# A change to a kernel

A Trainium2 kernel in raw Bass. Each change is traced through the code before it is run; then its result is given, and at the end why.

## The inputs

From the reference program:

~~~python
kernel_name = 'mk_seq_postln_d1_jaxref_r8_44db34'
~~~

The reference program's inputs, by name, type and shape:

~~~text
L0_attn_hidden_states: float32 [2, 1024, 512]
L0_attn_up_w: float32 [128, 512]
L0_attn_gate_w: float32 [128, 512]
L0_attn_local_point: float32 [128]
L0_attn_local_approx_output: float32 [512, 128]
L0_attn_fuse_weight: float32 [512, 128, 6]
L0_attn_discount_factor: float32 [6]
L0_attn_ffn_gate_w: float32 [1248, 512]
L0_attn_ffn_up_w: float32 [1248, 512]
L0_attn_ffn_down_w: float32 [512, 1248]
L0_ffn_c1_w: float32 [16, 512]
L0_ffn_c2_w: float32 [1792, 16]
L0_ffn_w1: float32 [1792, 512]
L0_ffn_w2t: float32 [1792, 512]
~~~

## The kernel

This version passes the check below. Parts that the changes do not touch are left out, as marked.

~~~python
from contextlib import ExitStack, contextmanager
import concourse.bass as bass
from concourse import mybir
F32 = mybir.dt.float32
F16 = mybir.dt.float16
BF16 = mybir.dt.bfloat16
I32 = mybir.dt.int32
U8 = mybir.dt.uint8
ALU = mybir.AluOpType
ACT = mybir.ActivationFunctionType
AX = mybir.AxisListType
P = 128
TOKENS, H, S, G = 2048, 512, 128, 6
F1, F2, RANK, SPARSITY = 1248, 1792, 16, 32
THD, EPS = 2.5, 1e-5
KC = H // P
GT = 512
GROUPS = TOKENS // GT
TPG = GT // P
C1 = -(-F1 // P)
C2 = F2 // P
U1, U2 = C1 // 2, C2 // 2
BLOCKS = F2 // SPARSITY
COPIES = P // RANK
PICK_COLS = 448
PICKS = F2 // PICK_COLS
PB = PICK_COLS // SPARSITY
BPC = P // SPARSITY
W2_SLOT, W1_SLOT = 2 * H, 3 * H
W2_SHIFT = 2 * W2_SLOT
W2_AT = 0
AUX_AT = W2_AT + C2 * W2_SLOT
AUX_WORDS = 2048
W1_AT = AUX_AT + AUX_WORDS
BIG_WORDS = W1_AT + C1 * W1_SLOT
TERMS = G + 1
RING = 3
XT_AT = W2_AT
FUSE_AT = XT_AT + 2 * KC * GT
UG_AT = FUSE_AT + (TERMS + 1) * H
TERM_AT = UG_AT + KC * 2 * S
UNUSED_AT = TERM_AT + TERMS * GT
assert UNUSED_AT + TPG * H <= W1_AT - W1_SLOT
# ... lines 44 to 53 stand in the diff
    def did(self, instruction):
        instruction.then_inc(self.sem, 1)
        self.n += 1
    def settle(self):
        self.engine.wait_ge(self.sem, self.base + self.n)
    @contextmanager
    def loop(self, start, end, per):
# ... lines 61 to 66 left out
def program(nc, x, x_t, ug_t, point, discount, fuse_t, w1_all, c1_rep, c2_rep, w2_all, consts, out):
    ctx = ExitStack()
    with ctx:
        def sb(name, shape, dt):
            return ctx.enter_context(nc.sbuf_tensor(name, shape, dt))
        def sem(name):
            return ctx.enter_context(nc.semaphore(name))
        big = sb("big", [P, 2 * BIG_WORDS], F16)
        big16, big32 = big[:, :], big[:, :].bitcast(F32)
        rows = sb("rows", [P, GROUPS * TPG, H], F32)
        xs = sb("xs", [P, GROUPS * 2 * KC * GT], F16)
        work = sb("work", [P, 2 * 3072], F16)
        work32 = work[:, :].bitcast(F32)
        c2_stack = sb("c2_stack", [P, F2], BF16)
        c1_parts = sb("c1_parts", [P, 2 * KC * P], F16)
# ... lines 82 to 95 stand in the diff
        x_exp, x_scale, x_inv = sc[:, 16:20], sc[:, 20:24], sc[:, 24:28]
        w_max, w_exp, w_scale, w_inv = sc[:, 28:30], sc[:, 30:32], sc[:, 32:34], sc[:, 34:36]
        gate_out, up_out, down_out = sc[:, 36:40], sc[:, 40:44], sc[:, 44:48]
        w1_part_max = sc[:, 36:42]
        spare, hid_out = sc[:, 48:52], sc[:, 52:53]
        factor = sc[:, 53:53 + G]
        c1_part, c1_spare, c1_exp, c1_scale, c1_inv = [sc[:, i:i + 1] for i in range(59, 64)]
# ... lines 103 to 110 left out
        def words(at, n):
            return big32[:, at:at + n]
# ... lines 113 to 115 left out
        def fuse_part(m, part):
            at = 2 * (FUSE_AT + m * H) + part * H
            return big16[:, at:at + H]
        def term_part(m, part, a=0, n=GT):
            at = 2 * (TERM_AT + m * GT) + part * GT + a
# ... lines 121 to 125 left out
        def w1_part(s, k, part):
            at = 2 * W1_AT + k * 2 * H + part * H
            return lambda a, n: big16[:, bass.ds(s * (2 * W1_SLOT) + (at + a), n)]
        def w2_part(c, k, part):
            at = 2 * W2_AT + k * 2 * H + part * H
            return lambda a, n: big16[:, bass.ds(c * (2 * W2_SLOT) + (at + a), n)]
        def x_part16(g, part, kc, a=0, n=GT):
            return xs[:, bass.ds(g * (2 * KC * GT) + ((part * KC + kc) * GT + a), n)]
        act32 = [work32[:, j * GT:(j + 1) * GT] for j in range(2)]
        def act_part(pair, j, part, a=0, n=GT):
            return work[:, bass.ds((pair % 2) * (4 * GT) + (4 * GT + (2 * j + part) * GT + a), n)]
# ... lines 137 to 140 left out
        c2_round = spare_x(GROUPS - 1, 2 * KC * P, F2).bitcast(BF16)
        a32 = AUX_AT
        x1_part = [big16[:, 2 * a32 + i * H:2 * a32 + (i + 1) * H] for i in range(2)]
        a16 = 2 * (a32 + H)
        z_rest = words(a32 + H, P)
        z_hi = big16[:, a16 + 256:a16 + 384].bitcast(BF16)
        z_mid = big16[:, a16 + 384:a16 + 512].bitcast(BF16)
        z_stack = big16[:, a16 + 512:a16 + 640].bitcast(BF16)
# ... lines 149 to 158 stand in the diff
        acc = [bank(f"acc{t}") for t in range(TPG)]
        pick_bank = [pick_a, pick_b]
        fuse_in = [sem(f"fuse_in{i}") for i in range(3)]
        vectors_in, const_in, small_in, c2_in = [sem(n) for n in ("vectors_in", "const_in", "small_in", "c2_in")]
        ug_in = [sem(f"ug_in{kc}") for kc in range(KC)]
        xt_in = [[sem(f"xt_in{g}_{kc}") for kc in range(KC)] for g in range(GROUPS)]
        rows_in = [sem(f"rows_in{g}") for g in range(GROUPS)]
# ... lines 166 to 171 stand in the diff
        x1t_ready, z_ready, score_ready = sem("x1t_ready"), sem("z_ready"), sem("score_ready")
        hid_ready, sparse_ready = sem("hid_ready"), sem("sparse_ready")
        factor_ready, fuse_hi, u_copied, xhi_ready = sem("factor_ready"), sem("fuse_hi"), sem("u_copied"), sem("xhi_ready")
        term_hi, c2_cast = sem("term_hi"), sem("c2_cast")
        point_negated = sem("point_negated")
        sum_copied = sem("sum_copied")
        silu_ready, act_hi = sem("silu_ready"), sem("act_hi")
        w1_hi, w2_hi = sem("w1_hi"), sem("w2_hi")
        x1_hi, x1t_copied, c1_hi = sem("x1_hi"), sem("x1t_copied"), sem("c1_hi")
        act_lo, peak_ready, term_lo = sem("act_lo"), sem("peak_ready"), sem("term_lo")
        fuse_lo = sem("fuse_lo")
        vstep = sem("vstep")
        delta_ready, terms_ready, banks_added = sem("delta_ready"), sem("terms_ready"), sem("banks_added")
        term_scaled, fuse_scaled, c2_rest = sem("term_scaled"), sem("fuse_scaled"), sem("c2_rest")
        max_part, x_scaled, w_scaled, xlo_ready = sem("max_part"), sem("x_scaled"), sem("w_scaled"), sem("xlo_ready")
        w1_lo, w2_lo, swiglu_ready = sem("w1_lo"), sem("w2_lo"), sem("swiglu_ready")
# ... lines 188 to 194 stand in the diff
        W2_PIECES = ((2, 5), (5, 8), (8, 12), (0, 2), (12, C2))
        W2_PLAN = (0, 1, 3, 4, 9, 10, 12, 13, C2)
        N1 = GROUPS * C1
        def added(phase, g, t):
            return TPG * (1 + GROUPS * phase) + TPG * g + (t + 1)
        act_passed, vector_passed, tensor_passed = sem("act_passed"), sem("vector_passed"), sem("tensor_passed")
        FUSE_LOADS = ((0, 3), (3, 6), (6, TERMS))
# ... lines 202 to 205 left out
        def apart(engine, passed):
            engine.sem_inc(passed, 1)
        block = ctx.enter_context(nc.Block())
        @block.sync
        def _(sp):
            for kc in range(KC):
                sp.dma_start(ug[:, kc * 2 * S:(kc + 1) * 2 * S], ug_t[:, kc * 2 * S:(kc + 1) * 2 * S]).then_inc(ug_in[kc], 16)
                sp.dma_start(xt[0][:, kc * GT:(kc + 1) * GT], x_t[:, kc, 0:GT]).then_inc(xt_in[0][kc], 16)
            def load_xt(g):
                for kc in range(KC):
                    sp.dma_start(xt[g % 2][:, kc * GT:(kc + 1) * GT], x_t[:, kc, g * GT:(g + 1) * GT]).then_inc(xt_in[g][kc], 16)
            for dst, src in ((point_sb[:, :], point), (disc_sb[:, :], discount)):
                sp.dma_start(dst, src).then_inc(vectors_in, 16)
            for i, (m0, m1) in enumerate(FUSE_LOADS):
                sp.dma_start(words(FUSE_AT + (m0 + 1) * H, (m1 - m0) * H), fuse_t[:, m0 * H:m1 * H]).then_inc(fuse_in[i], 16)
            sp.dma_start(const_sb[:, :], consts).then_inc(const_in, 16)
            load_xt(1)
            sp.dma_start(c1_raw, c1_rep).then_inc(small_in, 16)
            sp.dma_start(c2_raw, c2_rep).then_inc(c2_in, 16)
            half = C1 // 2 * W1_SLOT
            def load_w1(i):
                sp.dma_start(w1_raw[:, i * half:(i + 1) * half], w1_all[:, i * half:(i + 1) * half]).then_inc(w1_in[i], 16)
            load_w1(0)
            for g in (2, 3):
                sp.wait_ge(delta_pre_ready, g - 1)
                sp.wait_ge(xlo_ready, g - 1)
                load_xt(g)
            load_w1(1)
            sp.wait_ge(taylor_ready, GROUPS * TPG)
            for i, (c0, c1) in enumerate(W2_PIECES):
                if c0 == 0:
                    sp.wait_ge(xlo_ready, GROUPS)
# ... lines 238 to 247 stand in the diff
                sp.dma_start(out[tile * P:(tile + 1) * P, :], rows[:, tile, :]).then_inc(out_done, 16)
# ... lines 249 to 260 stand in the diff
                    if free is not None:
                        pe.wait_ge(banks_added, free(t))
                    if t == 0 or free is not None:
                        apart(pe, tensor_passed)
                    for ap, wp in ((0, 0), (0, 1), (1, 0)):
                        mm = nc.tensor.matmul(acc[t][:, :], act_part(pair, j, ap, t * P, P), weights(wp)(0, H),
                                              start=(first and ap == wp), stop=(last and ap == 1))
                    if done is not None:
                        mm.then_inc(done, 1)
            ug_v = ug.rearrange("p (k s) -> p k s", k=KC)
            def peaks(i, parts, dst):
# ... lines 272 to 274 left out
                for c, part in enumerate(parts):
                    mm = nc.tensor.matmul(dst[:, c * P:(c + 1) * P], part.broadcast_to([P, P]), ident32, start=True, stop=True)
                mm.then_inc(peak_ready, 1)
# ... lines 278 to 289 left out
            def up_and_delta(g):
# ... lines 291 to 293 left out
                for i, (dst, col, done) in enumerate(products if g != 2 else products[::-1]):
# ... lines 295 to 300 left out
                    for kc in range(KC):
                        if g == 0 and col == 0:
                            pe.wait_ge(ug_in[kc], 16)
                        if i == 0:
                            pe.wait_ge(xt_in[g][kc], 16)
                        mm = nc.tensor.matmul(dst[:, :], ug_v[:, kc, col:col + S], xt[g % 2][:, kc * GT:(kc + 1) * GT],
                                              start=(kc == 0), stop=(kc == KC - 1))
                    mm.then_inc(done, 1)
# ... lines 309 to 311 left out
            def taylor(g):
                for m in range(TERMS):
# ... lines 314 to 316 left out
                    for t in range(TPG):
                        if m == 0 and g:
                            pe.wait_ge(sum_copied, (g - 1) * TPG + t + 1)
                        for tp, fp in ((0, 0), (0, 1), (1, 0)):
                            mm = nc.tensor.matmul(acc[t][:, :], term_part(m, tp, t * P, P), fuse_part(m, fp),
                                                  start=(m == 0 and tp == fp), stop=(m == G and tp == 1))
                        if m == G:
                            mm.then_inc(taylor_ready, 1)
                    if m < G:
                        mm.then_inc(term_used, 1)
# ... lines 327 to 332 left out
            def transposes(tile, dst, free):
                pe.wait_ge(x1_lo, tile + 1)
                pe.wait_ge(score_used, free)
                for part in range(2):
                    for kc in range(KC):
                        mm = nc.tensor.transpose(dst[:, :].bitcast(F16)[:, part * H + kc * P:part * H + (kc + 1) * P],
                                                 x1_part[part][:, kc * P:(kc + 1) * P], ident16[:, :])
                mm.then_inc(x1t_ready, 1)
            def z_product(tile, g, t, dst, free):
                pe.wait_ge(score_used, free)
                pe.wait_ge(x1t_copied, tile + 1)
                for kc in range(KC):
                    for wp, xp in ((0, 0), (0, 1), (1, 0)):
                        mm = nc.tensor.matmul(dst[:, 0:P], c1_parts[:, (wp * KC + kc) * P:(wp * KC + kc + 1) * P],
# ... lines 347 to 354 stand in the diff
                for j in range(2):
                    n = g * C1 + u * 2 + j
                    s = (C1 - 1 - j) - u * 2
                    if not (start and j == 0):
                        pe.wait_ge(silu_ready, n)
                    if converted:
                        pe.wait_ge(w1_lo, 3 * n + 1)
                    split_product(pa, lambda part: w1_part(s, 0, part), g).then_inc(gate_ready, 1)
                    if after_gate is not None and j == 0:
                        after_gate()
                    if tile is not None:
                        if j == 1:
                            pe.wait_ge(score_used, tile * PICKS + (PICKS + 1))
# ... lines 368 to 372 left out
                    split_product(pb, lambda part: w1_part(s, 1, part), g).then_inc(up_ready, 1)
                    if tile is not None:
                        if j == 1:
                            pe.wait_ge(score_used, tile * PICKS + (PICKS + 2))
                        scores(tile, 2 * j + 1, pick_b)
            def down(g, u, kind, tile=None):
                before = g * U1 + u - 1
                for j in range(2):
                    m = before * 2 + j
                    slot = (C1 - 1 - j) - (u - 1) * 2 if kind != "last" else 1 - j
                    pe.wait_ge(act_lo, m + 1)
                    first, last = kind == "first" and j == 0, kind == "last" and j == 1
# ... lines 385 to 412 left out
            pe.wait_ge(c2_stacked, 1)
# ... lines 414 to 421 left out
            def second2(g, u, kind, after_first):
                before = g * U2 + u - 1
                for j in range(2):
                    c = (u - 1) * 2 + j if kind != "last" else C2 - 2 + j
                    pe.wait_ge(act_lo, N1 + before * 2 + j + 1)
                    first, last = kind == "first" and j == 0, kind == "last" and j == 1
                    second_product(before + GROUPS * U1, j, lambda part: w2_part(c, 1, part), first, last,
                                   done=sparse_ready if last else None,
# ... lines 430 to 450 stand in the diff
                    for j in range(2):
                        pe.wait_ge(act_lo, before * 2 + j + 1)
                        second_product(before, j, lambda part: w1_part(1 - j, 2, part), False, j == 1,
                                       done=down_ready if j else None)
                        if j == 0:
                            after_third()
                    return
                second2(g, u, kind, after_third)
            pe.wait_ge(w2_lo, 2 * C2 + 4)
            pe.wait_ge(silu_ready, N1)
            pe.wait_ge(swiglu_ready, N1)
            def none():
                pass
            def s(tile, k):
                def go():
                    if k >= 2:
                        pe.wait_ge(score_used, tile * PICKS + (PICKS + k - 1))
# ... lines 468 to 476 left out
            with pe.Fori(0, 2) as g:
                for i in range(2):
                    tile = g * 2 + ((GROUPS - 1) * TPG + i)
                    if i == 0:
                        unit2(g, 1, none, none, none, "first")
                        unit2(g, 2, lambda: transposes(tile, pick_a, tile * PICKS + 3), z2(tile), s(tile, 0), "middle")
                    else:
                        unit2(g, 5, z2(tile), none, s(tile, 0), "middle")
                    unit2(g, 3 * i + 3, s(tile, 1), none, s(tile, 2), "middle")
                    if i == 0:
                        unit2(g, 4, s(tile, 3), none, none, "middle")
# ... lines 488 to 495 stand in the diff
                    unit2(3, 0, none, none, none, "last")
            before = GROUPS * U2 - 1
            pe.wait_ge(act_lo, N1 + before * 2 + 2)
            for t in range(TPG):
                for j in range(2):
                    for ap, wp in ((0, 0), (0, 1), (1, 0)):
                        mm = nc.tensor.matmul(acc[t][:, :], act_part(before + GROUPS * U1, j, ap, t * P, P),
                                              w2_part(C2 - 2 + j, 1, wp)(0, H), start=False, stop=(j == 1 and ap == 1))
                mm.then_inc(sparse_ready, 1)
        @block.scalar
        def _(act):
            act.wait_ge(vectors_in, 16 * 2)
            act.activation(factor, disc_sb[:, :], ACT.Exp, scale=-1.0).then_inc(factor_ready, 1)
            def fuse_high(m):
                if m:
                    act.wait_ge(fuse_lo, m)
                act.activation(fuse_part(m, 0), fuse_raw[m], ACT.Copy, scale=fuse_scale[:, m:m + 1]).then_inc(fuse_hi, 1)
            def x_hi(g, i):
                act.wait_ge(x_scaled, g + 1)
                act.activation(xs[:, bass.ds(g * (2 * KC * GT), KC * GT)], xt[i], ACT.Copy,
                               scale=x_scale[:, bass.ds(g, 1)]).then_inc(xhi_ready, 1)
# ... lines 517 to 524 left out
            def copy_sums(g):
                for t in range(TPG):
                    act.wait_ge(taylor_ready, g * TPG + t + 1)
                    act.activation(rows[:, g * TPG + t, :], acc[t][:, :], ACT.Copy, scale=t_inv[:, g:g + 1]).then_inc(sum_copied, 1)
            def terms_high(g):
# ... lines 530 to 533 left out
                act.activation(term[g * TERMS % RING], u_bank(g)[:, :], ACT.Copy, scale=t_in[:, g:g + 1]).then_inc(u_copied, 1)
                for m in range(TERMS):
# ... lines 536 to 556 left out
                    if g == 3 and m == 4:
                        act.wait_ge(c2_stacked, 1)
# ... lines 559 to 561 left out
            def w1_high(d0, d1):
                for d in range(d0, d1):
                    s = C1 - 1 - d
                    for k in range(3):
                        if d:
                            act.wait_ge(w1_lo, 3 * (d - 1) + k + 1)
                        act.activation(w1_part(s, k, 0)(0, H), w1_raw[:, s * W1_SLOT + k * H:s * W1_SLOT + (k + 1) * H],
                                       ACT.Copy, scale=w_scale[:, 0:1]).then_inc(w1_hi, 1)
# ... lines 570 to 588 left out
            def swiglu(g, u, start=False, tile=None, slots=None):
                pair = g * U1 + u
                for j in range(2):
                    n = g * C1 + u * 2 + j
                    act.wait_ge(gate_ready, n + 1)
                    if not start:
                        act.wait_ge(act_lo, n - 1)
                    apart(act, act_passed)
                    act.activation(act32[j], pa[:, :], ACT.Silu, scale=gate_out[:, bass.ds(g, 1)]).then_inc(silu_ready, 1)
# ... lines 598 to 601 left out
                    act.activation(act_part(pair, j, 0), act32[j], ACT.Copy).then_inc(act_hi, 1)
# ... lines 603 to 609 left out
            def x1_high(tile):
                act.wait_ge(x1_ready, tile + 1)
                apart(act, act_passed)
                act.activation(x1_part[0], rows[:, bass.ds(tile, 1), :].rearrange("p a m -> p (a m)"), ACT.Copy,
                               scale=X1_SCALE).then_inc(x1_hi, 1)
            def x1t_copy(g, t, src):
                act.wait_ge(x1t_ready, g * TPG + (t + 1))
                apart(act, act_passed)
                dst = xs[:, bass.ds(g * (2 * KC * GT), 2 * KC * GT)].rearrange("p (k t) -> p k t", k=2 * KC)
                act.activation(dst[:, :, bass.ds(t * P, P)], src[:, :].bitcast(F16).rearrange("p (k t) -> p k t", k=2 * KC),
                               ACT.Copy).then_inc(x1t_copied, 1)
            def w2_high(c0, c1):
                act.wait_ge(w_scaled, 2)
                with act.Fori(c0, c1) as c:
                    for k in range(2):
                        act.wait_ge(w2_lo, c * 2 + (k + 1))
                        apart(act, act_passed)
                        act.activation(w2_part(c, k, 0)(0, H), big32[:, bass.ds(c * W2_SLOT + (W2_AT + W2_SHIFT + k * H), H)],
                                       ACT.Copy, scale=w_scale[:, 1:2]).then_inc(w2_hi, 1)
# ... lines 629 to 645 left out
            act.wait_ge(w2_lo, 2 * C2 + 4)
            with act.Fori(1, GROUPS - 1) as g:
                with act.Fori(1, U1) as u:
                    swiglu(g, u, tile=g * TPG + u - (TPG + 1))
                swiglu(g + 1, 0)
            with act.Fori(1, U1) as u:
                swiglu(GROUPS - 1, u, tile=u + (GROUPS - 1) * TPG - (TPG + 1))
# ... lines 653 to 664 stand in the diff
                    x1_high(high + (GROUPS - 1) * TPG)
            with act.Fori(0, 2) as g:
                hidden(g, 0)
                hidden(g, 1, high=g * 2)
                hidden(g, 2, copy=g * 2)
                hidden(g, 3)
                hidden(g, 4, high=g * 2 + 1)
                x1t_copy(GROUPS - 1, g * 2 + 1, pick_a)
                hidden(g, 5)
                hidden(g, 6)
            with act.Fori(2, GROUPS) as g:
                with act.Fori(0, U2) as u:
                    hidden(g, u)
        @block.gpsimd
        def _(pool):
            def low(pair, j, n):
                pool.wait_ge(act_hi, n + 1)
                nc.gpsimd.tensor_tensor(act_part(pair, j, 1), act32[j], act_part(pair, j, 0), ALU.subtract).then_inc(act_lo, 1)
# ... lines 683 to 703 left out
        def _(dve):
            v = nc.vector
            steps = Steps(dve, vstep)
            step, settle = steps.did, steps.settle
            dve.sem_inc(banks_added, TPG * (1 + GROUPS))
            dve.sem_inc(score_used, PICKS)
            dve.sem_inc(w2_lo, 4)
            def power_scales(m, e, s, inv, signal):
# ... lines 712 to 717 left out
                v.tensor_scalar(s, e, -1.0, float((254 + TOP) << 23), ALU.mult, ALU.add).then_inc(signal, 1)
            def take_tile(tile, t, scalar):
                r = rows[:, bass.ds(tile, 1), :].rearrange("p a m -> p (a m)")
                v.scalar_tensor_tensor(out=r, in0=acc[t][:, :], scalar=scalar, in1=r,
                                       op0=ALU.mult, op1=ALU.add).then_inc(banks_added, 1)
# ... lines 723 to 730 left out
            def rest_c2():
                dve.wait_ge(c2_cast, 1)
                v.scalar_tensor_tensor(out=c2_raw, in0=c2_round, scalar=c2_later, in1=c2_raw,
                                       op0=ALU.mult, op1=ALU.add).then_inc(c2_rest, 1)
            def stack_c2():
                dve.wait_ge(c2_cast, 2)
                v.scalar_tensor_tensor(out=c2_stack[:, :], in0=c2_round, scalar=c2_last, in1=c2_raw,
                                       op0=ALU.mult, op1=ALU.add).then_inc(c2_stacked, 1)
            def w1_max(i):
                dve.wait_ge(w1_in[i // 3], 16)
                at = (i // 3 * 5 + i % 3 * 2) * W1_SLOT
# ... lines 742 to 903 left out
            v.tensor_reduce(w_part[:, 0:1], w1_part_max, axis=AX.X, op=ALU.max).then_inc(max_part, 1)
# ... lines 905 to 907 left out
            def swiglu(g, u, j):
                n = g * C1 + u * 2 + j
                dve.wait_ge(up_ready, n + 1)
                dve.wait_ge(silu_ready, n + 1)
                v.scalar_tensor_tensor(out=act32[j], in0=pb[:, :], scalar=up_out[:, bass.ds(g, 1)], in1=act32[j],
                                       op0=ALU.mult, op1=ALU.mult).then_inc(swiglu_ready, 1)
# ... lines 914 to 919 left out
            def moments(g, phase, tiles=range(TPG)):
                for t in tiles:
                    dve.wait_ge(banks_added, added(phase, g, t))
                    apart(dve, vector_passed)
                    step(v.bn_stats(stats[:, t, :], row(g, t)))
                settle()
                apart(dve, vector_passed)
                for t in tiles:
                    step(v.bn_aggr(mv[:, t, :], stats[:, t, :]))
            def normalise(g, signal, tiles=range(TPG)):
                at = slice(tiles[0], tiles[-1] + 1)
                ve_, y_, ya_ = ve[:, at], y[:, at], ya[:, at]
                settle()
                step(v.tensor_scalar(ve_, mv[:, at, 1], EPS, None, ALU.add))
                settle()
                step(v.tensor_scalar(ya_.bitcast(I32), ve_.bitcast(I32), 1, None, ALU.logical_shift_right))
                settle()
                step(v.tensor_scalar(y_.bitcast(I32), ya_.bitcast(I32), -1.0, float(0x5F3759DF), ALU.mult, ALU.add))
                settle()
                for _ in range(NEWTON):
                    step(v.scalar_tensor_tensor(out=ya_, in0=y_, scalar=-0.5, in1=y_, op0=ALU.mult, op1=ALU.mult))
                    settle()
                    step(v.tensor_tensor(ya_, ya_, ve_, ALU.mult))
                    settle()
                    step(v.scalar_tensor_tensor(out=y_, in0=ya_, scalar=1.5, in1=y_, op0=ALU.add, op1=ALU.mult))
                    settle()
                for t in tiles:
                    v.tensor_scalar(row(g, t), row(g, t), mv[:, t, 0:1], y[:, t:t + 1],
                                    ALU.subtract, ALU.mult).then_inc(signal, 1)
            NEWTON = 3
            NORM_STEPS = 2 * TPG + 3 + 3 * NEWTON
            def x1_low(tile):
                dve.wait_ge(x1_hi, tile + 1)
                v.scalar_tensor_tensor(out=x1_part[1], in0=rows[:, bass.ds(tile, 1), :].rearrange("p a m -> p (a m)"),
                                       scalar=X1_SCALE, in1=x1_part[0], op0=ALU.mult, op1=ALU.subtract).then_inc(x1_lo, 1)
            def stack_z(tile, src):
                dve.wait_ge(z_ready, tile + 1)
                z = src[:, 0:P]
                step(v.tensor_copy(z_hi, z))
                settle()
                step(v.scalar_tensor_tensor(out=z_rest, in0=z_hi, scalar=z_later, in1=z, op0=ALU.mult, op1=ALU.add))
                settle()
                step(v.tensor_copy(z_mid, z_rest))
# ... lines 963 to 968 stand in the diff
                b = k % 2
                s = src[:, 0:PICK_COLS].rearrange("p (b j) -> p b j", j=SPARSITY)
                h = hit[b].rearrange("p (b j) -> p b j", j=SPARSITY)
                r = rank[b].rearrange("p (b j) -> p b j", j=SPARSITY)
                dve.wait_ge(score_ready, q + 1)
                step(v.tensor_reduce(block_max[b], s, axis=AX.X, op=ALU.max))
                settle()
                v.tensor_tensor(h, s, block_max[b].unsqueeze(2).broadcast_to([P, PB, SPARSITY]), ALU.is_equal).then_inc(score_used, 1)
# ... lines 977 to 984 stand in the diff
                    for k in range(2):
                        dve.wait_ge(w2_hi, c * 2 + (k + 1))
                        v.scalar_tensor_tensor(out=w2_part(c, k, 1)(0, H), in0=big32[:, bass.ds(c * W2_SLOT + (W2_AT + W2_SHIFT + k * H), H)],
                                               scalar=w_scale[:, 1:2], in1=w2_part(c, k, 0)(0, H),
                                               op0=ALU.mult, op1=ALU.subtract).then_inc(w2_lo, 1)
            def w2_max(i):
# ... lines 991 to 994 left out
            def w2_peak():
                settle()
                v.tensor_reduce(w_part[:, 2:3], w2_part_max, axis=AX.X, op=ALU.max).then_inc(max_part, 1)
# ... lines 998 to 1004 left out
            for u in range(U1):
                for j in range(2):
# ... lines 1007 to 1026 left out
                        w2_max(3)
                        w2_max(4)
                        w2_peak()
                    if u == U1 - 1:
                        w2_low(W2_PLAN[2 * j + 1], W2_PLAN[2 * j + 2])
            for j in range(2):
                w2_low(W2_PLAN[4 + 2 * j], W2_PLAN[5 + 2 * j])
# ... lines 1034 to 1042 stand in the diff
                if nxt is not None:
                    x1_low(nxt)
# ... lines 1045 to 1051 stand in the diff
                normalise(g - 1, x1_ready)
                swiglu(g, 1, 1)
                x1_low(g * TPG - TPG)
                with steps.loop(2, U1, TILE_STEPS) as u:
                    unit1(g, u, (g - 1) * TPG + (u - 2), (g - 1) * TPG + (u - 1))
            dve.wait_ge(w2_lo, 2 * C2 + 4)
            for g in range(GROUPS):
                dve.wait_ge(rows_in[g], 16)
            take(0, down_ready, down_out[:, 0:1])
            with steps.loop(1, GROUPS - 1, NORM_STEPS + TPG * TILE_STEPS) as g:
                group1(g)
# ... lines 1063 to 1120 stand in the diff
                moments(3, 2, [t])
            normalise(3, rows_out)
INPUTS = ["x", "x_t", "ug_t", "point", "discount", "fuse_t", "w1_all", "c1_rep", "c2_rep", "w2_all", "consts"]
def constants():
    import numpy as np
    c = np.zeros((P, CONST_COLS), np.float32)
    for p in range(P):
        piece = p // RANK
# ... lines 1129 to 1136 stand in the diff
           L0_ffn_c1_w, L0_ffn_c2_w, L0_ffn_w1, L0_ffn_w2t):
    import numpy as np
    import concourse.bacc as bacc
    from concourse import mybir as _mybir
    from concourse.bass_utils import run_bass_kernel_spmd
    a = np.asarray
    X = a(L0_attn_hidden_states).reshape(TOKENS, H)
# ... lines 1144 to 1155 left out
    arrays = {
# ... lines 1157 to 1160 left out
        "discount": np.tile(a(L0_attn_discount_factor).reshape(1, G), (P, 1)),
        "fuse_t": fuse.transpose(1, 2, 0).reshape(S, -1),
        "w1_all": np.stack([gate, up, down], axis=2).reshape(P, -1),
        "c1_rep": np.tile(a(L0_ffn_c1_w).T.reshape(KC, P, RANK).transpose(1, 0, 2), (1, 1, COPIES)).reshape(P, -1),
        "c2_rep": np.tile(a(L0_ffn_c2_w).T, (COPIES, 1)),
# ... lines 1166 to 1175 left out
~~~

## The check

Each version is built for the chip and then run in the instruction-level simulator with its race detector on. The run must end, and the outputs must be finite and agree with the reference within bounds. A version can fail by a data race, a semaphore race, a deadlock, NaN or inf, wrong values, a read of memory that it has not written, or a refusal by the build. The simulator fills memory that was never written with NaN and refuses most reads of bytes that still belong to an earlier tile.

## Change 1, to the kernel above

~~~diff
--- before.py
+++ after.py
@@ -44,10 +44,10 @@
 TOP = 13
 X1_SCALE = 2.0 ** 9
 HID_SCALE = 2.0 ** -17
-CONST_COLS = 4 + SPARSITY + P
+CONST_COLS = 5 + SPARSITY + P
 PEAK_PARTS = (2, 3, 5, 7, 9, 10, 11)
 PEAK_X1, PEAK_W1, PEAK_W2 = 2, GROUPS + 1, GROUPS + 2
-LOWER = 2.0 ** 34
+SPREAD_TILES = GROUPS * TPG + 1
 class Steps:
     def __init__(self, engine, sem):
         self.engine, self.sem, self.base, self.n = engine, sem, 0, 0
@@ -82,14 +82,14 @@
         const_sb = sb("const_sb", [P, CONST_COLS], F32)
         ident16 = sb("ident16", [P, P], F16)
         rev16 = sb("rev16", [P, SPARSITY], F16)
-        winner = sb("winner", [P, GROUPS * TPG, BLOCKS], U8)
         point_sb = sb("point_sb", [P, 1], F32)
         disc_sb = sb("disc_sb", [P, G], F32)
         sc = sb("sc", [P, 64], F32)
         small = sb("small", [P, 44], F32)
         z_later, z_last, c2_later, c2_last = [const_sb[:, i:i + 1] for i in range(4)]
-        rev32 = const_sb[:, 4:4 + SPARSITY]
-        ident32 = const_sb[:, 4 + SPARSITY:4 + SPARSITY + P]
+        own_rank = const_sb[:, 4:5]
+        rev32 = const_sb[:, 5:5 + SPARSITY]
+        ident32 = const_sb[:, 5 + SPARSITY:5 + SPARSITY + P]
         x_part, peak = sc[:, 0:4], sc[:, 5:8]
         w2_part_max = sc[:, 0:5]
         w_part = sc[:, 8:12]
@@ -149,10 +149,13 @@
         hit = [big16[:, a16 + 640 + i * PICK_COLS:a16 + 640 + (i + 1) * PICK_COLS] for i in range(2)]
         rank = [big16[:, a16 + 1536 + i * PICK_COLS:a16 + 1536 + (i + 1) * PICK_COLS] for i in range(2)]
         block_max = [words(a32 + H + 1216 + i * 16, PB) for i in range(2)]
-        lower16 = words(a32 + H + 1248, P // 2).bitcast(BF16)
-        assert a32 + H + 1248 + P // 2 <= W1_AT
-        mask_at = 2 * (W1_AT + 5 * W1_SLOT)
-        mask = big16[:, mask_at:mask_at + TPG * 2 * P].bitcast(BF16)
+        winner = big16[:, a16 + 2496:a16 + 2496 + 2 * BLOCKS]
+        turned = big16[0:BLOCKS, a16 + 2608:a16 + 2608 + P]
+        assert a16 + 2608 + P <= 2 * W1_AT
+        def spread(g, c):
+            at = 2 * (W1_AT + 7 * W1_SLOT) + c * GT
+            return big16[:, bass.ds((g % 2) * (-8 * W1_SLOT) + at, GT)]
+        spread_rows = nc.dram_tensor("spread_rows", [BLOCKS, SPREAD_TILES * P], F16).ap()
         def bank(name):
             return ctx.enter_context(nc.psum_tensor(name, [P, 512], F32))
         pa, pb, pick_a, pick_b = bank("pa"), bank("pb"), bank("pick_a"), bank("pick_b")
@@ -166,6 +169,10 @@
         w1_in = [sem("w1_in0"), sem("w1_in1")]
         w2_in = [sem(f"w2_in{i}") for i in range(5)]
         out_done = sem("out_done")
+        spread_out = sem("spread_out")
+        spread_in = [sem(f"spread_in{g}") for g in range(GROUPS)]
+        turned_free = sem("turned_free")
+        winner_ready, winner_turned, turned_copied = sem("winner_ready"), sem("winner_turned"), sem("turned_copied")
         u_ready, delta_pre_ready, taylor_ready = sem("u_ready"), sem("delta_pre_ready"), sem("taylor_ready")
         term_used, delta_sized = sem("term_used"), sem("delta_sized")
         gate_ready, up_ready, down_ready = sem("gate_ready"), sem("up_ready"), sem("down_ready")
@@ -188,7 +195,7 @@
         x1_ready, x1_lo, z_stacked, score_used = sem("x1_ready"), sem("x1_lo"), sem("z_stacked"), sem("score_used")
         c1_scaled, c1_lo = sem("c1_scaled"), sem("c1_lo")
         f_scaled, t_scaled = sem("f_scaled"), sem("t_scaled")
-        c2_stacked, mask_ready, rows_out = sem("c2_stacked"), sem("mask_ready"), sem("rows_out")
+        c2_stacked, masked, rows_out = sem("c2_stacked"), sem("masked"), sem("rows_out")
         W1_BEFORE = 2
         W1_BEFORE_UP = {(0, 0): (2, 3), (0, 1): (3, 4), (1, 0): (4, 5), (1, 1): (5, 6), (2, 0): (6, 7), (2, 1): (7, 8), (3, 0): (9, 10)}
         W1_AFTER_UP = {(2, 1): (8, 9)}
@@ -238,10 +245,41 @@
                 if c1 == C2:
                     sp.wait_ge(w1_lo, 3 * C1)
                 sp.dma_start(w2_raw[:, c0 * W2_SLOT:c1 * W2_SLOT], w2_all[:, c0 * W2_SLOT:c1 * W2_SLOT]).then_inc(w2_in[i], 16)
-            for g in range(GROUPS - 1):
+            sp.sem_inc(turned_free, 1)
+            def store_turned(i):
+                sp.wait_ge(turned_copied, i + 1)
+                sp.dma_start(spread_rows[:, i * P:(i + 1) * P], turned).then_inc(spread_out, 16)
+                sp.wait_ge(spread_out, 16 * (i + 1))
+                sp.sem_inc(turned_free, 1)
+            def load_spread(g):
+                at = 2 * (W1_AT + 7 * W1_SLOT) - (g % 2) * 8 * W1_SLOT
+                dst = big16[:, at:at + C2 * GT].rearrange("p (c t) -> p c t", c=C2)
+                src = spread_rows[:, (g * TPG + 1) * P:((g + 1) * TPG + 1) * P].rearrange("(c b) t -> b c t", b=BPC)
+                for b in range(BPC):
+                    sp.dma_start(dst[b * SPARSITY:(b + 1) * SPARSITY, :, :],
+                                 src[b:b + 1, :, :].broadcast_to([SPARSITY, C2, GT])).then_inc(spread_in[g], 16)
+            def store_rows(g):
                 sp.wait_ge(rows_out, TPG * (g + 1))
                 sp.dma_start(out[g * GT:(g + 1) * GT, :].rearrange("(t p) m -> p t m", p=P),
                              rows[:, g * TPG:(g + 1) * TPG, :]).then_inc(out_done, 16)
+            LAST = GROUPS - 1
+            for i in range(LAST * TPG):
+                store_turned(i)
+            sp.wait_ge(gate_ready, LAST * C1 + 7)
+            load_spread(0)
+            sp.wait_ge(hid_ready, 1)
+            load_spread(1)
+            store_turned(LAST * TPG)
+            store_turned(LAST * TPG + 1)
+            sp.wait_ge(masked, C2)
+            load_spread(2)
+            store_rows(0)
+            for i in range(LAST * TPG + 2, SPREAD_TILES):
+                store_turned(i)
+            sp.wait_ge(masked, 2 * C2)
+            load_spread(3)
+            for g in range(1, LAST):
+                store_rows(g)
             for t in range(TPG):
                 tile = (GROUPS - 1) * TPG + t
                 sp.wait_ge(rows_out, tile + 1)
@@ -249,12 +287,12 @@
             sp.wait_ge(out_done, 16 * (GROUPS - 1 + TPG))
         @block.tensor
         def _(pe):
-            def split_product(dst, weights, g, stop=True):
+            def split_product(dst, weights, g):
                 apart(pe, tensor_passed)
                 for kc in range(KC):
                     for wp, xp in ((0, 0), (0, 1), (1, 0)):
                         mm = nc.tensor.matmul(dst[:, :], weights(wp)(kc * P, P), x_part16(g, xp, kc),
-                                              start=(kc == 0 and wp == xp), stop=(stop and kc == KC - 1 and wp == 1))
+                                              start=(kc == 0 and wp == xp), stop=(kc == KC - 1 and wp == 1))
                 return mm
             def second_product(pair, j, weights, first, last, done=None, free=None):
                 for t in range(TPG):
@@ -347,8 +385,15 @@
                                               x_part16(g, xp, kc, t * P, P),
                                               start=(kc == 0 and wp == xp), stop=(kc == KC - 1 and wp == 1))
                 mm.then_inc(z_ready, 1)
+                turn_winner(tile, dst)
+            def turn_winner(i, dst):
+                pe.wait_ge(winner_ready, i + 1)
+                nc.tensor.transpose(dst[:, :].bitcast(F16)[0:BLOCKS, H:H + P],
+                                    winner[:, bass.ds(((i + 1) % 2) * BLOCKS, BLOCKS)], ident16[:, :]).then_inc(winner_turned, 1)
             def scores(tile, k, dst):
                 pe.wait_ge(z_stacked, tile + 1)
+                if k == 1:
+                    pe.wait_ge(turned_copied, tile + 1)
                 nc.tensor.matmul(dst[:, 0:PICK_COLS], z_stack, c2_stack[:, k * PICK_COLS:(k + 1) * PICK_COLS],
                                  start=True, stop=True).then_inc(score_ready, 1)
             def unit1(g, u, tile=None, start=False, converted=False, after_gate=None):
@@ -430,21 +475,15 @@
                                    free=(lambda t: added(2, g - 1, t)) if first else None)
                     if j == 0:
                         after_first()
-            def hidden(dst, c, g, unit, j):
+            def hidden(dst, c, g):
                 apart(pe, tensor_passed)
-                split_product(dst, lambda part: w2_part(c, 0, part), g, stop=False)
-                if j == 0:
-                    pe.wait_ge(mask_ready, unit + 1)
-                for t in range(TPG):
-                    mm = nc.tensor.matmul(dst[:, t * P:(t + 1) * P], mask[:, (t * 2 + j) * P:(t * 2 + j + 1) * P],
-                                          lower16, start=False, stop=(t == TPG - 1))
-                mm.then_inc(hid_ready, 1)
+                split_product(dst, lambda part: w2_part(c, 0, part), g).then_inc(hid_ready, 1)
             def unit2(g, u, after_first, after_hidden, after_third, kind, start=False, by_tile=False):
                 for j, dst in enumerate((pa, pb)):
                     n = g * C2 + u * 2 + j
                     if not start:
-                        pe.wait_ge(act_hi, N1 + n - 1)
-                    hidden(dst, u * 2 + j, g, g * U2 + u, j)
+                        pe.wait_ge(masked, n - 1)
+                    hidden(dst, u * 2 + j, g)
                     (after_first, after_hidden)[j]()
                 if kind == "phase 1":
                     before = GROUPS * U1 - 1
@@ -488,8 +527,10 @@
                         transposes(tile + 1, pick_a, tile * PICKS + (PICKS + 3))
                     else:
                         unit2(g + 1, 0, s(tile, 3), none, none, "last")
+            def last_winner():
+                turn_winner(GROUPS * TPG, pick_b)
             for g in (2, 3):
-                unit2(g, 1, none, none, none, "first")
+                unit2(g, 1, none, last_winner if g == 2 else none, none, "first")
                 with pe.Fori(2, U2) as u:
                     unit2(g, u, none, none, none, "middle")
                 if g == 2:
@@ -653,12 +694,11 @@
             def hidden(g, u, high=None, copy=None):
                 for j in range(2):
                     n = g * C2 + u * 2 + j
-                    act.wait_ge(hid_ready, n + 1)
+                    act.wait_ge(masked, n + 1)
                     act.wait_ge(act_lo, N1 + n - 1)
                     apart(act, act_passed)
-                    act.activation(act32[j], (pa, pb)[j][:, :], ACT.Relu, scale=HID_SCALE)
-                    act.activation(act_part(GROUPS * U1 + g * U2 + u, j, 0), (pa, pb)[j][:, :], ACT.Relu,
-                                   scale=HID_SCALE).then_inc(act_hi, 1)
+                    act.activation(act_part(GROUPS * U1 + g * U2 + u, j, 0), act32[j], ACT.Relu, scale=HID_SCALE)
+                    act.activation(act32[j], act32[j], ACT.Relu, scale=HID_SCALE).then_inc(act_hi, 1)
                     if copy is not None and j == 0:
                         x1t_copy(GROUPS - 1, copy, pick_a)
                 if high is not None:
@@ -963,6 +1003,10 @@
                 settle()
                 v.scalar_tensor_tensor(out=z_stack, in0=z_mid, scalar=z_last, in1=z_rest,
                                        op0=ALU.mult, op1=ALU.add).then_inc(z_stacked, 1)
+            def copy_turned(i, src):
+                dve.wait_ge(winner_turned, i + 1)
+                dve.wait_ge(turned_free, i + 1)
+                v.tensor_copy(turned, src[:, :].bitcast(F16)[0:BLOCKS, H:H + P]).then_inc(turned_copied, 1)
             Z_STEPS, PICK_STEPS = 3, 3
             def pick(tile, k, src):
                 q = tile * PICKS + k
@@ -977,8 +1021,11 @@
                 dve.wait_ge(score_used, PICKS + q + 1)
                 step(v.tensor_tensor(r, h, rev16[:, :].unsqueeze(1).broadcast_to([P, PB, SPARSITY]), ALU.mult))
                 settle()
-                step(v.tensor_reduce(winner[:, bass.ds(tile, 1), k * PB:(k + 1) * PB].rearrange("p a b -> p (a b)"), r,
-                                     axis=AX.X, op=ALU.max))
+                last = v.tensor_reduce(winner[:, bass.ds((tile % 2) * BLOCKS + k * PB, PB)], r, axis=AX.X, op=ALU.max)
+                if k == PICKS - 1:
+                    last.then_inc(winner_ready, 1)
+                else:
+                    step(last)
             def w2_low(c0, c1):
                 dve.wait_ge(w_scaled, 2)
                 with dve.Fori(c0, c1) as c:
@@ -1034,9 +1081,10 @@
                 swiglu(1, 0, j)
                 w2_low(W2_PLAN[5 + 2 * j], W2_PLAN[6 + 2 * j])
             dve.wait_ge(w2_lo, 2 * C2 + 4)
-            step(v.tensor_scalar(lower16, ident32, -LOWER, None, ALU.mult))
+            v.tensor_scalar(winner, ident32[:, 0:2 * BLOCKS], 0.0, None, ALU.mult).then_inc(winner_ready, 1)
             def unit1(g, u, tile, nxt=None):
                 stack_z(tile, pick_b)
+                copy_turned(tile, pick_b)
                 pick(tile, 0, pick_a)
                 swiglu(g, u, 0)
                 pick(tile, 1, pick_b)
@@ -1045,7 +1093,7 @@
                 pick(tile, 2, pick_a)
                 swiglu(g, u, 1)
                 pick(tile, 3, pick_b)
-            TILE_STEPS = Z_STEPS + PICKS * PICK_STEPS
+            TILE_STEPS = Z_STEPS + PICKS * PICK_STEPS - 1
             def group1(g):
                 moments(g - 1, 1)
                 swiglu(g, 1, 0)
@@ -1063,58 +1111,60 @@
                 unit1(g + 1, 0, g * TPG - 1)
                 take(g, down_ready, down_out[:, bass.ds(g, 1)])
             group1(GROUPS - 1)
-            def make_mask(g, u):
-                if not (isinstance(g, int) and isinstance(u, int) and g == u == 0):
-                    dve.wait_ge(hid_ready, (g * U2 + u) * 2)
-                shape = [P, TPG, 2 * BPC, SPARSITY]
-                v.tensor_tensor(mask.rearrange("p (t b j) -> p t b j", t=TPG, b=2 * BPC),
-                                rev16[:, :].unsqueeze(1).unsqueeze(1).broadcast_to(shape),
-                                winner[:, bass.ds(g * TPG, TPG), bass.ds(u * (2 * BPC), 2 * BPC)].unsqueeze(3).broadcast_to(shape),
-                                ALU.not_equal).then_inc(mask_ready, 1)
+            def mask_hidden(g, u):
+                if isinstance(u, int) and u == 0:
+                    dve.wait_ge(spread_in[g], 16 * BPC)
+                for j in range(2):
+                    n = g * C2 + u * 2 + j
+                    dve.wait_ge(hid_ready, n + 1)
+                    dve.wait_ge(act_lo, N1 + n - 1)
+                    apart(dve, vector_passed)
+                    v.scalar_tensor_tensor(out=act32[j], in0=spread(g, u * 2 + j), scalar=own_rank, in1=(pa, pb)[j][:, :],
+                                           op0=ALU.is_equal, op1=ALU.mult).then_inc(masked, 1)
             tile = (GROUPS - 1) * TPG - 1
             settle()
-            dve.wait_ge(up_ready, N1)
-            make_mask(0, 0)
             stack_z(tile, pick_b)
-            for k in range(PICKS):
-                pick(tile, k, pick_bank[k % 2])
-            make_mask(0, 1)
+            copy_turned(tile, pick_b)
+            pick(tile, 0, pick_a)
+            pick(tile, 1, pick_b)
+            mask_hidden(0, 0)
+            pick(tile, 2, pick_a)
+            pick(tile, 3, pick_b)
             take(GROUPS - 1, down_ready, down_out[:, GROUPS - 1:GROUPS])
-            def picked_units(g, norm):
+            def picked_units(g, phase):
+                settle()
+                moments((GROUPS - 1, 0)[g], phase)
+                mask_hidden(g, 1)
+                normalise((GROUPS - 1, 0)[g], (x1_ready, rows_out)[g])
                 for i in range(2):
                     tile = g * 2 + ((GROUPS - 1) * TPG + i)
-                    if g or i:
-                        make_mask(g, 3 * i + 1)
-                    if i == 0:
-                        norm()
-                    else:
-                        pick(tile - 1, 3, pick_b)
                     x1_low(tile)
-                    make_mask(g, 3 * i + 2)
+                    if i:
+                        mask_hidden(g, 4)
                     stack_z(tile, pick_b)
+                    copy_turned(tile, pick_b)
+                    mask_hidden(g, 3 * i + 2)
                     pick(tile, 0, pick_a)
-                    make_mask(g, 3 * i + 3)
                     pick(tile, 1, pick_b)
+                    mask_hidden(g, 3 * i + 3)
                     pick(tile, 2, pick_a)
-                make_mask(g + 1, 0)
-                pick(tile, 3, pick_b)
+                    if i:
+                        mask_hidden(g + 1, 0)
+                    pick(tile, 3, pick_b)
                 take(g, sparse_ready, hid_out)
-            def norm_phase1():
-                moments(GROUPS - 1, 1)
-                normalise(GROUPS - 1, x1_ready)
-            def norm_phase2(g):
-                moments(g, 2)
-                normalise(g, rows_out)
-            picked_units(0, norm_phase1)
-            picked_units(1, lambda: norm_phase2(0))
-            settle()
+            picked_units(0, 1)
+            picked_units(1, 2)
             for g in (2, 3):
-                make_mask(g, 1)
-                norm_phase2(g - 1)
+                settle()
+                moments(g - 1, 2)
+                mask_hidden(g, 1)
+                normalise(g - 1, rows_out)
+                if g == 2:
+                    copy_turned(GROUPS * TPG, pick_b)
                 with dve.Fori(2, U2) as u:
-                    make_mask(g, u)
+                    mask_hidden(g, u)
                 if g == 2:
-                    make_mask(3, 0)
+                    mask_hidden(3, 0)
                     take(2, sparse_ready, hid_out)
             for t in range(TPG):
                 take(3, sparse_ready, hid_out, [t])
@@ -1129,8 +1179,9 @@
         for at, cut in ((0, piece // 3), (2, piece % 3)):
             c[p, at] = -1.0 if cut >= 1 else 0.0
             c[p, at + 1] = -1.0 if cut == 2 else 0.0
-    c[:, 4:4 + SPARSITY] = np.arange(SPARSITY, 0, -1)
-    c[:, 4 + SPARSITY:] = np.eye(P)
+    c[:, 4] = SPARSITY - np.arange(P) % SPARSITY
+    c[:, 5:5 + SPARSITY] = np.arange(SPARSITY, 0, -1)
+    c[:, 5 + SPARSITY:] = np.eye(P)
     return c
 def kernel(L0_attn_hidden_states, L0_attn_up_w, L0_attn_gate_w, L0_attn_local_point, L0_attn_local_approx_output,
            L0_attn_fuse_weight, L0_attn_discount_factor, L0_attn_ffn_gate_w, L0_attn_ffn_up_w, L0_attn_ffn_down_w,
~~~

### Trace

1. Hunks in order.
- Constants: `CONST_COLS` grows by 1 and `LOWER` becomes `SPREAD_TILES` = 4*4+1 = 17.
- Buffers: the U8 `winner` tensor, `lower16` and `mask` go. New are `own_rank`, a two-half fp16 `winner`, `turned`, `spread` inside `big`, and DRAM `spread_rows`.
- Semaphores: `spread_out`, `spread_in`, `turned_free`, `winner_ready`, `winner_turned`, `turned_copied`; `masked` replaces `mask_ready`.
- SP: `store_turned`, `load_spread`, reordered row stores.
- PE: `turn_winner` in `z_product`, an extra wait in `scores`, `hidden` without mask matmuls, `unit2` waiting on `masked`.
- ACT: `hidden` waits on `masked` and reads `act32[j]`.
- DVE: `copy_turned`, `mask_hidden`, a new order in the tail, `TILE_STEPS` less one.
- Host: one constant column for `own_rank`.

2. Space. `a16` = 2*(14336+512) = 29696. `block_max` ends at fp16 offset a16+2492. `winner` takes a16+2496 to a16+2608 and `turned` ends at a16+2736 = 32432, below 2*W1_AT = 32768. Even `spread` starts at 32768+14*1536 = 54272 and ends at 61440, below 63488. Odd `spread` covers 41984 to 49152, which is slots 3, 4 and part of 5. All in bounds.

3. Is `winner` defined before its first read? The zero fill follows `dve.wait_ge(w2_lo, 2 * C2 + 4)`, so the raw w2 bytes there are finished with. It increments `winner_ready` to 1. `turn_winner(0)` waits for 1 and reads half (0+1)%2 = 1, which is zeros. For i = 12 it reads half 1, which tile 11 wrote (11%2 = 1). For i = 16 it reads half 1, tile 15. The overwrite of a half by tile t comes after `copy_turned(t)`, which waits for `winner_turned` ≥ t+1, so the read of tile t-2 is over.

4. Step counts. `pick` makes 3 steps and the k = 3 call makes 2, so a tile has 3+12-1 = 14. That agrees with `TILE_STEPS = Z_STEPS + PICKS * PICK_STEPS - 1`. The picks left outside loops need no declared total.

5. Do spread loads overwrite weights in use? `load_spread(0)` waits for `gate_ready` 37, the gate of group 3, unit 3, j = 0. Slots 9 to 7 have no later gate or up product. Their down products belong to `down(3,1)` and `down(3,2)`; the call sites stand in omitted lines. `load_spread(1)` waits for `hid_ready` 1, after the phase-1 gates and ups. `load_spread(2)` waits for `masked` 14 and `load_spread(3)` for 28, each the end of the previous user. The DRAM rows are settled by `sp.wait_ge(spread_out, 16 * (i + 1))`.

6. Values. The first hit has rank 32-index; `own_rank` is 32 - p%32. Row (c b) goes to partitions 32b to 32b+31, so chunk c, partition p gets block 4c + p//32. Equality times PSUM, then Relu with scale, gives the intended masked hidden value. The operation has one PSUM input, a legal form.

7. The new transpose and its bank. `z_product` increments `z_ready`, then `turn_winner` writes fp16 columns 512:640 of the same `dst`. `stack_z` reads `src[:, 0:P]` of `pick_b` once `z_ready` arrives. Does anything keep the two apart? `pe.wait_ge(winner_ready, i + 1)` is met by the previous tile's last pick, usually earlier. The Trainium skill's PSUM page says a TensorE write and a VectorE read in one bank and quadrant collide even at disjoint columns. So a conflict is possible. It depends on timing, and on whether the detector works per bank or per byte.

8. Reuse of `pa`, `pb`, `act32`. PE waits for `masked` n-1 before hidden n, so n-2 is consumed. `mask_hidden` waits for `act_lo` N1+n-1, so the Pool subtraction of n-2 is over. ACT waits for `masked` n+1. These cover the data between the engines, but ACT now waits for DVE's `masked` where it once waited for PE's `hid_ready`.

9. Tail by hand, g = 0, i = 0. Before the loop DVE does `mask_hidden(0,0)`, `masked` = 2. In `picked_units(0,1)`: moments, `mask_hidden(0,1)` (4), normalise, `x1_low(12)`. ACT runs `hidden(0,0)`, then `hidden(0,1,high=0)`, whose `masked` waits of 3 and 4 are met, then `x1_high(12)`. So `x1_low(12)` passes. DVE continues with `stack_z`, `copy_turned`, `mask_hidden(0,2)` (6), picks 0 and 1, `mask_hidden(0,3)` (8), picks 2 and 3. PE issues hidden n = 8 after `masked` 7 and n = 9 after 8, so these proceed.

10. i = 1, tile 13. DVE's order is `x1_low(tile)` and then `if i: mask_hidden(g, 4)`. `x1_low(13)` begins with `dve.wait_ge(x1_hi, tile + 1)`, that is 14. Who raises `x1_hi` to 14? ACT's `hidden(g, 4, high=g * 2 + 1)` calls `x1_high(1 + 12)`, but under `if high is not None:`, which stands after the j loop. That loop first executes `act.wait_ge(masked, n + 1)` for n = 8 and 9, needing `masked` 9 and 10.

11. Can another increment break this? `masked` is incremented only in `mask_hidden`, and DVE has issued units 0 to 3, giving 8. `x1_hi` is incremented in `x1_high`, whose own `x1_ready` tile+1 wait ties it to the tile sequence; tile 13 is reached only here. ACT waits for `masked` 9, which only DVE's next block can supply, and DVE waits for `x1_hi` 14. Before the change ACT's wait was on `hid_ready`, and `make_mask(g, 3 * i + 1)`, unit 4 for i = 1, stood before `x1_low(tile)`, so the cycle is new.

12. Remaining SP order. After `load_spread(1)` SP stores i = 12, then waits in `store_turned(13)` for the copy of tile 13, which DVE never reaches. SP is a victim of the cycle and cannot release it.

13. Weighing. The bank overlap of step 7 comes earlier in time but depends on the schedule and on the granularity of the detector. The cycle between `x1_low(13)` and ACT's `hidden(0,4)` occurs on every schedule. The forecast is a hang, with the PSUM conflict the main alternative.

Verdict before the run: it deadlocks (chance of passing: 3 in 100).

### Result

The version failed with a data race.

~~~text
PsumBankConflict: PSUM bank conflict (core 0): DVE READ(pick_b) and the earlier PE WRITE(pick_b) both use PSUM bank 3, partitions 0-31, and nothing orders them: the earlier instruction is PE instruction #880 and engine DVE is only synchronized with PE instructions through #879.
Prior Instruction I-1530 :  PE Matmult wait:S[winner_ready]>=R[PE_tmp_1385] out=[dt.float16@pick_b_set+512:[[1024, 56], [1, 128]]] in=[dt.float16@ident16_set:[[128, 128], [1, 128]], dt.float16@big_set+32248:[[63488, 128], [1, 56]]] start_tensor_calc=True stop_tensor_calc=True is_transpose=True tile_size=(128, 64) tile_position=(0, 0)  update:S[winner_turned]++1
Current Instruction I-7617 : DVE TensorCopy wait:S[z_ready]>=R[DVE_tmp_7614] out=[dt.bfloat16@big_set+29952:[[63488, 128], [1, 128]]] in=[dt.float32@pick_b_set:[[512, 128], [1, 128]]]  update:S[vstep]++1
~~~

## Trying a fix

Step 7 found this: PE #880 is the `turn_winner` transpose into `pick_b`, and `z_ready` covers only #879. `stack_z` must also wait for `winner_turned`. Two `masked` cycles need mending too: step 10's, and `stack_z(12)` waiting, through `x1t_copied` 13, on `masked` 5 from `mask_hidden(0, 2)`.

~~~diff
--- before.py
+++ after.py
@@ -995,4 +995,5 @@
             def stack_z(tile, src):
                 dve.wait_ge(z_ready, tile + 1)
+                dve.wait_ge(winner_turned, tile + 1)
                 z = src[:, 0:P]
                 step(v.tensor_copy(z_hi, z))
@@ -1139,10 +1140,10 @@
                 for i in range(2):
                     tile = g * 2 + ((GROUPS - 1) * TPG + i)
-                    x1_low(tile)
                     if i:
                         mask_hidden(g, 4)
+                    x1_low(tile)
+                    mask_hidden(g, 3 * i + 2)
                     stack_z(tile, pick_b)
                     copy_turned(tile, pick_b)
-                    mask_hidden(g, 3 * i + 2)
                     pick(tile, 0, pick_a)
                     pick(tile, 1, pick_b)
~~~

The added wait puts both `stack_z` reads after the transpose, whose `winner_ready` the previous tile has already raised. Unit 4 is masked before `x1_low(13)`, and unit 2 before `stack_z(12)`, so ACT can reach `x1_high` and `x1t_copy`. Unit 5 needs `hid_ready` 12, which needs no `stack_z(13)`. Step counts stay the same. The left-out PE lines and the spread loads over old weights remain the risk; a pass is more likely than not. Chance of passing: 77 in 100.

The patched version passed the check.

The pass confirms the added `winner_turned` wait as a cure, in the simulator and not on a chip. `copy_turned` needed that wait anyway; what goes is the overlap of the transpose with the first z read. The two moves of `mask_hidden` were not run alone, and the cycle needed the one past `stack_z` only for unit 2. "the previous tile has already raised": for tile 0 it is the zero fill.

## Why change 1 failed

The rule is the one that step 7 takes from the Trainium skill's PSUM page: a TensorE write and a VectorE read in one bank and quadrant must be ordered, whatever their columns. Before the change the z product's last matmul was PE's last write to the bank until `scores`, which waits for `z_stacked`, so `z_ready` was enough. By that page a chip is harmed when the two overlap: an error status, and reads that return wrong data. Not run on a chip.

The trace in hindsight. Step 13 went wrong. Step 7 had found the reported pair, but step 13 called it something that "depends on the schedule and on the granularity of the detector". Step 7 itself cited the rule that disjoint columns collide, which answers the granularity doubt. The missing order needs no lucky timing. The printed code shows it already at tile 0, where the zero fill meets `winner_ready` 1 and `stack_z` stands before `copy_turned`. That is in phase 1, long before tile 13.

The cycle of steps 10 and 11 is in the code. But step 9 let DVE pass `stack_z` for tile 12 and so missed the earlier cycle that the try names. By the code DVE would stop at tile 12 with `masked` at 4, and SP would stop in `store_turned(12)`, not in `store_turned(13)` as step 12 says. DVE would thus not reach the 8 that step 11 counts, nor the cycle that step 13 says "occurs on every schedule". No run shows either cycle: the race stopped the version first, and the patched version had both removed before it ran to its end.

To carry over. When a PE write is added to a PSUM bank after the matmul that signals the bank's reader, check that the added write and the read are ordered if they share a quadrant, even at disjoint columns: the reader waits for the write, or the write for the reader. Rank a missing order that occurs at the first tile ahead of a deadlock many tiles later.
